# A change to a kernel

A Trainium2 kernel in raw Bass. Each change is traced through the code before it is run; then its result is given, and at the end why.

## The inputs

From the reference program:

~~~python
kernel_name = 'mk_xattn_ffn_d1_seqx_r2_a729a8'
~~~

The reference program's inputs, by name, type and shape:

~~~text
x: float32 [8, 1024, 512]
ctx_768: float32 [8, 64, 384]
L0_xattn_Wq: float32 [512, 512]
L0_xattn_bq: float32 [512]
L0_xattn_Wk: float32 [384, 512]
L0_xattn_bk: float32 [512]
L0_xattn_Wv: float32 [384, 512]
L0_xattn_bv: float32 [512]
L0_xattn_Wo: float32 [512, 512]
L0_xattn_bo: float32 [512]
L0_ffn_W1: float32 [512, 2048]
L0_ffn_b1: float32 [2048]
L0_ffn_quantum_phases: float32 [2048]
L0_ffn_quantum_weights_real: float32 [2048]
L0_ffn_quantum_weights_imag: float32 [2048]
L0_ffn_W2: float32 [2048, 512]
L0_ffn_b2: float32 [512]
~~~

## The kernel

This version passes the check below. Parts that the changes do not touch are left out, as marked.

~~~python
from contextlib import ExitStack
import math
import numpy as np
import concourse.bass as bass
from concourse import mybir
F32 = mybir.dt.float32
F32R = mybir.dt.float32r
I32 = mybir.dt.int32
ALU = mybir.AluOpType
ACT = mybir.ActivationFunctionType
AX_X = mybir.AxisListType.X
P = 128
BANKS, BANK = 8, 512
B, N, C = 8, 1024, 512
HEADS, KEYS, CK = 16, 64, 384
FF = 2048
D = C // HEADS
SCALE = float(D) ** -0.5
CLAMP = 10000.0
EPS = 1e-5
TOK = 512
TILES = B * N // TOK
TPB = N // TOK
NB = TOK // P
KC = C // P
KK = CK // P
HG = P // D
GROUPS = TILES * KC
GB = TPB * KC
SG = HG * KEYS
PAIRS = HG // 2
FC = FF // P
HALF1 = FC // 2
ROUND = 1.5 * 2.0 ** 23
TWO_PI = 2.0 * math.pi
SIN_SCALE = 6.283185
PI_DOWN = 3.1415925
PI_A = 6.28125
PI_B = float(np.float32(np.round((TWO_PI - PI_A) * 2.0 ** 20) / 2.0 ** 20))
PI_C = TWO_PI - PI_A - PI_B
LAG_A = 2
LAG_B = 3
SCORE_BUFS = 3
STAGE = 2
ACTS = LAG_B + 1
XBUFS = 2
O_BUFS = 7
M_STEP, U_STEP = 5, 7
STEPS_A = GROUPS + LAG_A + NB
LN_AT, LN_AT0 = 5, 2
LAST_AT = 12, 1
TURN_AFTER = 5
GUARDED = TILES - 2
CONSTS = 12
PAR_REDUCED = 13
S_BANKS = NB * SG // BANK
STEP_AT = (0, 5, 10, 19)
def ring(at):
    return 2 + at % 6
def pt_bank(i, j):
    return ring(STEP_AT[i % KC] + j)
def q_bank(i):
    return ring(STEP_AT[(i - 1) % KC] + 2)
def xt_bank(T, k):
    return XT0_BANKS[k] if T == 0 else ring(STEP_AT[2] + 3 + k)
def y_bank(i):
    return ring(STEP_AT[i % KC] + 3 + (2 if i == GROUPS - 2 else KC) * (i % KC == 2))
def o_bank(i):
    return ring(STEP_AT[i % KC] + 4 + KC * (i % KC == 2))
XT0_BANKS = (3, 4, 6, 7)
K_BANKS, K_STEPS = (2, 3, 7, 5), (None, None, 0, 1)
V_BANKS, V_STEPS = (2, 6, 2, 7), (None, 0, 1, 2)
SUM_STEP = 1
WO_STEPS = (3, 4, 5, 5)
M_BANK = U_BANK = 4
Y2_BANK = NB
def has_burst(i):
    return i % KC == KC - 2 and i + 2 < GROUPS
def xattn_ffn(nc, x, ctx_768, wq, bq, wk, bk, wv, bv, bv_channels, wo, bo, w1, b1, phases, w_real, w_imag,
              w2, b2, out, x1_dram, v_dram, u_dram, turn_dram):
    x_rows = x.rearrange("b (t n p) c -> (b t) p n c", n=NB, p=P)
    x1_rows = x1_dram.rearrange("(t n p) c -> t p n c", n=NB, p=P)
    out_rows = out.rearrange("b (t n p) c -> (b t) p n c", n=NB, p=P)
    stack = ExitStack()
    with stack:
        def sem(name):
            return stack.enter_context(nc.semaphore(name))
        def sems(name, n):
            return [sem(f"{name}{i}") for i in range(n)]
        def sbuf(where, name, shape, dt=F32):
            return where.enter_context(nc.sbuf_tensor(name, shape, dt))
# ... lines 92 to 114 left out
        start = ExitStack()
        wk_hi = sbuf(start, "wk_hi", [P, KK, C], F32R)
        wk_lo = sbuf(start, "wk_lo", [P, KK, C], F32R)
        wv_hi = sbuf(start, "wv_hi", [P, KK, C], F32R)
        wv_lo = sbuf(start, "wv_lo", [P, KK, C], F32R)
        v_sb = sbuf(start, "v_sb", [P, B // 2, C])
        start.close()
        assert 4 * KK * C + (B // 2) * C <= 2 * HALF1 * C
        w1a_hi = sbuf(stack, "w1a_hi", [P, HALF1, KC, P], F32R)
        w1a_lo = sbuf(stack, "w1a_lo", [P, HALF1, KC, P], F32R)
        pa = ExitStack()
        wq_hi = sbuf(pa, "wq_hi", [P, KC, C], F32R)
        wq_lo = sbuf(pa, "wq_lo", [P, KC, C], F32R)
        kt = sbuf(pa, "kt", [P, KC, B * KEYS])
        kbd_hi = sbuf(pa, "kbd_hi", [P, KC, SG], F32R)
        kbd_lo = sbuf(pa, "kbd_lo", [P, KC, SG], F32R)
        q_hi = sbuf(pa, "q_hi", [P, 2, TOK], F32R)
        q_lo = sbuf(pa, "q_lo", [P, 2, TOK], F32R)
        EARLY = 2 * KC * C + KC * B * KEYS + 2 * KC * SG + 2 * 2 * TOK
# ... lines 134 to 136 left out
        vbd_lo = sbuf(pa, "vbd_lo", [P, KC, PAIRS, P], F32R)
        prob = sbuf(pa, "prob", [P, SCORE_BUFS, NB * HG, KEYS])
        halves = sbuf(pa, "halves", [P, NB * HG, KEYS // 2])
        pt_hi = sbuf(pa, "pt_hi", [P, PAIRS, TOK], F32R)
        pt_lo = sbuf(pa, "pt_lo", [P, PAIRS, TOK], F32R)
        first = ExitStack()
        ctx_sb = sbuf(first, "ctx_sb", [P, B // 2, CK])
        ctxt_hi = sbuf(first, "ctxt_hi", [P, KK, B * KEYS], F32R)
        sbuf(first, "o_hi_end", [P, TOK])
        wk_sb = sbuf(first, "wk_sb", [P, KK, C])
        wv_sb = sbuf(first, "wv_sb", [P, KK, C])
        bv_row = sbuf(first, "bv_row", [P, C])
        first.close()
        assert 2 * KK * C <= (O_BUFS - 1) * TOK
        o_hi = sbuf(pa, "o_hi", [P, O_BUFS, TOK], F32R)
        o_lo = sbuf(pa, "o_lo", [P, O_BUFS, TOK], F32R)
        wo_hi = sbuf(pa, "wo_hi", [P, KC, C], F32R)
        second = ExitStack()
        ctxt_lo = sbuf(second, "ctxt_lo", [P, KK, B * KEYS], F32R)
        second.close()
        wo_lo = sbuf(pa, "wo_lo", [P, KC, C], F32R)
        res = sbuf(pa, "res", [P, NB, C])
        u_sb = sbuf(pa, "u_sb", [B, C])
        k_masked = sbuf(pa, "k_masked", [P, HG, KEYS])
        v_mean = sbuf(pa, "v_mean", [P, KC, B])
        mask_k = sbuf(pa, "mask_k", [P, HG])
        v_masked = sbuf(pa, "v_masked", [P, PAIRS, P])
        mask_v = sbuf(pa, "mask_v", [P, PAIRS, P])
        top = sbuf(pa, "top", [P, 2, NB * HG])
        total = sbuf(pa, "total", [P, 2, NB * HG])
        inv = sbuf(pa, "inv", [P, 2, NB * HG])
        ctx_sum = sbuf(pa, "ctx_sum", [P, KK, B])
        ctx_rest = sbuf(pa, "ctx_rest", [P, KK, B])
        bv_sb = sbuf(pa, "bv_sb", [P, KC])
        vm_hi, vm_lo = (o[:, O_BUFS - 1, :].rearrange("p (k r b) -> p k r b", k=KC, b=B) for o in (o_hi, o_lo))
        wq_raw = prob[:].rearrange("p s h k -> p (s h k)")
        pa.close()
        pb = ExitStack()
        turns = sbuf(pb, "turns", [P, 2, TOK])
        frac = sbuf(pb, "frac", [P, 2, TOK])
        hid = sbuf(pb, "hid", [P, 2, TOK])
        act_hi = sbuf(pb, "act_hi", [P, ACTS, TOK], F32R)
        act_lo = sbuf(pb, "act_lo", [P, ACTS, TOK], F32R)
        b2_row = sbuf(pb, "b2_row", [P, C])
        xn = sbuf(pb, "xn", [P, NB, C])
        assert (3 * 2 + 2 * ACTS) * TOK + C + NB * C <= EARLY
        w1b_hi = sbuf(pb, "w1b_hi", [P, FC - HALF1, KC, P], F32R)
        w1b_lo = sbuf(pb, "w1b_lo", [P, FC - HALF1, KC, P], F32R)
        w2_hi = sbuf(pb, "w2_hi", [P, FC, C], F32R)
        early = ExitStack()
        sbuf(early, "w2_lo_begin", [P, FC - 4, C])
        turned_early = sbuf(early, "turned_early", [P, 2, 2 * C])
        early.close()
        w2_lo = sbuf(pb, "w2_lo", [P, FC, C], F32R)
        pb.close()
        psum = stack.enter_context(nc.psum_tensor("psum", [P, BANKS, BANK], F32))
        const_ready = sem("const_ready")
        bq_in = sem("bq_in")
        ctx_in, kw_in, vw_in, par_in, b2_in = (sem(n) for n in ("ctx_in", "kw_in", "vw_in", "par_in", "b2_in"))
        bk_in, bv_in, bv_row_in, bo_in = (sem(n) for n in ("bk_in", "bv_in", "bv_row_in", "bo_in"))
        ctxt_psum, ctxt_hi_done, ctxt_lo_done = sem("ctxt_psum"), sem("ctxt_hi_done"), sem("ctxt_lo_done")
        ctx_sum_done = sem("ctx_sum_done")
        kv_hi_done, kv_lo_done = sem("kv_hi_done"), sem("kv_lo_done")
        kt_psum, kt_done = sem("kt_psum"), sem("kt_done")
        vn_psum, vn_done, vn_stored = sem("vn_psum"), sem("vn_done"), sem("vn_stored")
        bq_scaled = sem("bq_scaled")
        vm_psum, vm_done, vm_hi_done, vm_lo_done = (sem(n) for n in ("vm_psum", "vm_done", "vm_hi_done", "vm_lo_done"))
        u_psum, u_done, u_stored = sem("u_psum"), sem("u_done"), sem("u_stored")
        par_step, par_sin = sem("par_step"), sem("par_sin")
        x_in = sems("x_in", XBUFS)
        x0_in, x1_in = sems("x0_in", NB), sems("x1_in", NB)
        res_in, x1_stored = sems("res_in", NB), sems("x1_stored", NB)
        out_stored, last_stored = sems("out_stored", XBUFS), sem("last_stored")
        wq_in, wo_in = sems("wq_in", KC), sems("wo_in", KC)
        stage_in = sems("stage_in", STAGE)
        w_hi_done, w_lo_done = sem("w_hi_done"), sem("w_lo_done")
        v_dma = sems("v_dma", 2)
# ... lines 214 to 241 left out
        FFN_CHUNKS = len(ffn_chunks)
        w1_split = {f: SPLIT0 + n + 1 for n, (kind, f) in enumerate(ffn_chunks) if kind == "w1"}
        w2_split = {f: SPLIT0 + n + 1 for n, (kind, f) in enumerate(ffn_chunks) if kind == "w2"}
        def chunk_source(n):
            kind, f = ffn_chunks[n]
            return w1[f] if kind == "w1" else w2[f * P:(f + 1) * P, :]
        def as_chunk(n, row):
            return row.rearrange("p (k m) -> p k m", m=P) if ffn_chunks[n][0] == "w1" else row
        def chunk_home(n):
            kind, f = ffn_chunks[n]
            if kind == "w2":
                return w2_hi[:, f, :], w2_lo[:, f, :]
            return (w1a_hi[:, f], w1a_lo[:, f]) if f < HALF1 else (w1b_hi[:, f - HALF1], w1b_lo[:, f - HALF1])
        def later_chunks(j):
            return range(min(HALF1 + STAGE * j, FFN_CHUNKS), min(HALF1 + STAGE * (j + 1), FFN_CHUNKS))
        def x_loads(T):
            return 16 * ((T + 1) // XBUFS - (T >= TILES and T % XBUFS == 0))
        def normalised(T):
            return x_sb[T % XBUFS] if T < TILES else xn
        def stats_blocks(i):
            if i == 0:
                return 1, range(NB)
            T, n = divmod(i + 2 * KC, KC)
            return T, range(0 if i == 1 else n, n + 1) if T < TILES else range(0)
        def scaled_tile(i):
            T, at = divmod(i + KC, KC)
            return 1 if i == 1 else T if at == 0 and 1 < T < TILES else None
        def next_keys(i):
            if i < KC - 1:
                return 0, i + 1
            b, at = divmod(i - 1 + KC, GB)
            return (b, at) if at < KC and 0 < b < B else None
        def next_values(i):
            b, at = divmod(i - 1 if i > GB else i - 2, GB)
            return (b, at) if at < KC and 0 <= b < B else None
        def half_blocks(part):
            return range(part * NB // 2, (part + 1) * NB // 2)
        SQ = 32
        xn_squares = xn[:].rearrange("p n c -> p (n c)").rearrange("p (q n j) -> p n q j", n=NB, j=SQ)
        to_turn = xn[:].rearrange("p n c -> p (n c)").rearrange("p (k b h x) -> p h k b x", k=KC, b=NB, h=2)
        def turn_place(t, half):
            return stage[:].rearrange("p s c -> p (s c)") if t else turned_early[:, half, :]
        def turned(t, half):
            return turn_place(t, half).rearrange("p (b k x) -> p k b x", b=NB, k=KC)
        def squares_out(t, half):
            return turn_place(t, half).rearrange("p (b y) -> p b y", b=NB)
# ... lines 288 to 291 left out
        def by_square(tokens):
            return tokens.rearrange("p (n a i) -> p n a i", n=NB, a=NB)
        def ln_at(t):
            return LN_AT if t else LN_AT0
        def turn_at(t, half):
            return ln_at(t) + TURN_AFTER + (2 if t else 1) * half
        block = stack.enter_context(nc.Block())
        @block.sync
        def _(sp):
            def load_chunk(n):
                if n >= STAGE:
                    sp.wait_ge(w_lo_done, SPLIT0 + n - STAGE + 1)
                sp.dma_start(as_chunk(n, stage[:, n % STAGE, :]), chunk_source(n)).then_inc(stage_in[n % STAGE], 16)
            def load_x(t):
                if t >= XBUFS:
                    sp.wait_ge(xt_psum, KC * (t - XBUFS + 1))
                sp.dma_start(x_sb[t % XBUFS][:], x_rows[t]).then_inc(x_in[t % XBUFS], 16)
            def store_values(n):
                sp.wait_ge(vn_done, n + 1)
                sp.dma_start(v_dram[2 * n:2 * n + 2].rearrange("b k c -> (b k) c"), v_sb[:, n, :])\
                    .then_inc(vn_stored, 16)
            def load_values(b):
                sp.wait_ge(vn_stored, 16 * (b // 2 + 1))
                if b >= 2:
                    sp.wait_ge(v_masked_done, KC * (b - 1))
                for half in range(2):
                    sp.dma_start(v_in[half * KEYS:(half + 1) * KEYS, b % 2, :], v_dram[b]).then_inc(v_dma[b % 2], 16)
            for blk in range(NB):
                sp.dma_start(x_sb[0][:, blk, :], x_rows[0][:, blk, :]).then_inc(x0_in[blk], 16)
            sp.dma_start(ctx_sb[:], ctx_768.rearrange("(n b) k c -> (b k) n c", b=2)).then_inc(ctx_in, 16)
            sp.dma_start(wk_sb[:], wk.rearrange("(k p) c -> p k c", p=P)).then_inc(kw_in, 16)
            for k in range(KC):
                sp.dma_start(wq_raw[:, k * C:(k + 1) * C], wq[k * P:(k + 1) * P, :]).then_inc(wq_in[k], 16)
            sp.dma_start(wv_sb[:], wv.rearrange("(k p) c -> p k c", p=P)).then_inc(vw_in, 16)
            sp.dma_start(bv_row[:], bv.partition_broadcast(P)).then_inc(bv_row_in, 16)
            for k in range(KC):
                sp.dma_start(res[:, k, :], wo[k * P:(k + 1) * P, :]).then_inc(wo_in[k], 16)
            load_x(1)
            sp.dma_start(bo_row[:], bo.partition_broadcast(P)).then_inc(bo_in, 16)
            store_values(0)
            for b in range(2):
                load_values(b)
            for n in range(STAGE):
                load_chunk(n)
            for t in range(2, 4):
                load_x(t)
            for n in range(1, B // 2):
                store_values(n)
            sp.wait_ge(w_lo_done, 2 * KC)
            for blk in range(NB):
                sp.dma_start(res[:, blk, :], x_rows[0][:, blk, :]).then_inc(res_in[blk], 16)
            sp.wait_ge(u_done, 1)
            sp.dma_start(u_dram, u_sb[:]).then_inc(u_stored, 16)
            for n in range(TILES * NB):
                t, blk = divmod(n, NB)
                sp.wait_ge(y_done, n + 1)
                sp.dma_start(x1_rows[t][:, blk, :], res[:, blk, :]).then_inc(x1_stored[blk], 16)
                if 0 < n < TILES * NB - NB + 1:
                    t1, blk1 = divmod(n + NB - 1, NB)
                    sp.wait_ge(x1_stored[blk1], 16 * t1)
                    sp.dma_start(res[:, blk1, :], x_rows[t1][:, blk1, :]).then_inc(res_in[blk1], 16)
                if blk == 1 and t + 4 < TILES:
                    load_x(t + 4)
                if blk == 2 and t % TPB == 0 and t // TPB + 2 < B:
                    load_values(t // TPB + 2)
# ... lines 357 to 366 left out
            def store_squares(t, half):
                sp.wait_ge(turn_done, 2 * t + half + 1)
                if t:
                    sp.wait_ge(turned_in[half], 16 * t)
                for a in range(NB):
                    sp.dma_start(moved_out[half, a], squares_out(t, half)[a * SQ:(a + 1) * SQ])\
                        .then_inc(moved[half], 16)
# ... lines 374 to 402 left out
        def _(pool):
            pool.memset(ident[:], 0.0).then_inc(const_ready, 1)
            pool.wait_ge(const_ready, 1)
            pool.memset(minus_half[:], -0.5).then_inc(const_ready, 1)
            pool.wait_ge(const_ready, 2)
            pool.memset(mask_k[:], 1.0).then_inc(const_ready, 1)
            pool.wait_ge(const_ready, 3)
            pool.memset(mask_v[:], 1.0).then_inc(const_ready, 1)
            pool.wait_ge(const_ready, 4)
            pool.memset(ones[:], 1.0).then_inc(const_ready, 1)
            pool.wait_ge(const_ready, 5)
            pool.affine_select(out=ident[:], in_=ident[:], compare_op=ALU.not_equal, fill=1.0, base=0,
                               pattern=[[-1, P]], channel_multiplier=1).then_inc(const_ready, 1)
            pool.wait_ge(const_ready, 6)
            pool.affine_select(out=mask_k[:], in_=mask_k[:], compare_op=ALU.is_ge, fill=0.0, base=0,
                               pattern=[[-D, HG]], channel_multiplier=1).then_inc(const_ready, 1)
            pool.wait_ge(const_ready, 7)
            pool.affine_select(out=mask_k[:], in_=mask_k[:], compare_op=ALU.is_ge, fill=0.0, base=D - 1,
                               pattern=[[D, HG]], channel_multiplier=-1).then_inc(const_ready, 1)
            for half in range(2):
                rows = slice(half * KEYS, (half + 1) * KEYS)
                pool.wait_ge(const_ready, 8 + 2 * half)
                pool.affine_select(out=mask_v[rows], in_=mask_v[rows], compare_op=ALU.is_ge, fill=0.0,
                                   base=-D * half, pattern=[[-2 * D, PAIRS], [1, P]], channel_multiplier=0)\
                    .then_inc(const_ready, 1)
                pool.wait_ge(const_ready, 9 + 2 * half)
                pool.affine_select(out=mask_v[rows], in_=mask_v[rows], compare_op=ALU.is_ge, fill=0.0,
                                   base=D * half + D - 1, pattern=[[2 * D, PAIRS], [-1, P]],
                                   channel_multiplier=0).then_inc(const_ready, 1)
            pool.wait_ge(const_ready, CONSTS)
            def rsqrt(T):
                pool.wait_ge(eps_done, T + 1)
                if T >= 2:
                    pool.wait_ge(xn_done, T - 1)
                pool.tensor_tensor(rstd[:, T % 2, :], var_eps[:, T % 2, :], minus_half[:], ALU.pow)\
                    .then_inc(rstd_done, 1)
            def mask_keys(b, g):
                if b == 0:
                    pool.wait_ge(kt_done, g + 1)
                if b or g:
                    pool.wait_ge(kbd_lo_done, b * KC + g)
                keys = kt[:, g, b * KEYS:(b + 1) * KEYS]
                pool.tensor_tensor(k_masked[:], keys.unsqueeze(1).to_broadcast([P, HG, KEYS]),
                                   mask_k[:].unsqueeze(2).to_broadcast([P, HG, KEYS]), ALU.mult)\
                    .then_inc(k_masked_done, 1)
            def mask_values(b, g):
                if g == 0:
                    pool.wait_ge(v_dma[b % 2], 32 * (b // 2 + 1))
                if b or g:
                    pool.wait_ge(vbd_lo_done, b * KC + g)
                values = v_in[:, b % 2, g * P:(g + 1) * P]
                pool.tensor_tensor(v_masked[:], values.unsqueeze(1).to_broadcast([P, PAIRS, P]), mask_v[:], ALU.mult)\
                    .then_inc(v_masked_done, 1)
            def q_to_lo(i):
                pool.wait_ge(q_hi_done, i + 1)
                pool.tensor_tensor(q_lo[:, i % 2, :], q_full[:], q_hi[:, i % 2, :].bitcast(F32), ALU.subtract)\
                    .then_inc(q_lo_done, 1)
            def add_output_bias(t, n):
                tile = x_sb[t % XBUFS]
                if t:
                    pool.wait_ge(x_in[t % XBUFS], x_loads(TILES + t))
                else:
                    pool.wait_ge(x1_in[n], 16)
                if t == 0 and n == 0:
                    pool.wait_ge(bo_in, 16)
                pool.tensor_tensor(tile[:, n, :], tile[:, n, :], bo_row[:], ALU.add).then_inc(x1_whole, 1)
            def add_last_bias(t, n):
                tile = x_sb[t % XBUFS]
                pool.wait_ge(xn_done, TILES + t + 1)
                pool.wait_ge(x1_whole, NB * t + n + 1)
                if t == 0 and n == 0:
                    pool.wait_ge(b2_in, 16)
                pool.tensor_tensor(tile[:, n, :], tile[:, n, :], b2_row[:], ALU.add).then_inc(x_biased, 1)
            rsqrt(0)
            mask_keys(0, 0)
            q_to_lo(0)
            for i in range(GROUPS + 1):
                if i:
                    rows = prob[:, (i - 1) % SCORE_BUFS]
                    pool.wait_ge(exp_done, i)
                    if i >= 2:
                        pool.wait_ge(total_done, i - 1)
                    pool.tensor_tensor(halves[:], rows[:, :, 0:KEYS // 2], rows[:, :, KEYS // 2:KEYS], ALU.add)\
                        .then_inc(halves_done, 1)
                if scaled_tile(i):
# ... lines 488 to 492 left out
                if i:
                    pool.wait_ge(inv_done, i)
                    rows = prob[:, (i - 1) % SCORE_BUFS]
                    pool.tensor_tensor(rows, rows, inv[:, (i - 1) % 2, :].unsqueeze(2)
                                       .to_broadcast([P, NB * HG, KEYS]), ALU.mult).then_inc(prob_done, 1)
                if i < GROUPS:
                    pool.wait_ge(top_done, i + 1)
                    rows = prob[:, i % SCORE_BUFS]
                    pool.tensor_tensor(rows, rows, top[:, i % 2, :].unsqueeze(2).to_broadcast([P, NB * HG, KEYS]),
                                       ALU.subtract).then_inc(shift_done, 1)
                if i + 1 < GROUPS:
# ... lines 504 to 507 left out
            def uniform(n, rows, tile, u_row, b):
                if n:
                    pool.wait_ge(fix_out, 16 * n)
                pool.dma_start(tile, rows(x_rows)).then_inc(fix_in, 16)
                pool.dma_start(u_row, u_dram[b].partition_broadcast(P)).then_inc(fix_in, 16)
                pool.wait_ge(fix_in, 32 * (n + 1))
                pool.tensor_tensor(tile, tile, u_row.unsqueeze(1).to_broadcast([P, tile.shape[1], C]), ALU.add)\
                    .then_inc(fix_add, 1)
                pool.wait_ge(fix_add, n + 1)
                pool.dma_start(rows(x1_rows), tile).then_inc(fix_out, 16)
# ... lines 518 to 560 left out
        def _(act):
            act.dma_start(bq_sb[:], bq).then_inc(bq_in, 16)
            act.dma_start(bk_sb[:], bk).then_inc(bk_in, 16)
            for n, vector in enumerate((phases, w_real, w_imag, b1)):
                act.dma_start(par[:, n, :], vector).then_inc(par_in, 16)
            act.dma_start(bv_sb[:], bv_channels).then_inc(bv_in, 16)
            def split_hi(n):
                act.wait_ge(stage_in[n % STAGE], 16 * (n // STAGE + 1))
                act.activation(chunk_home(n)[0], as_chunk(n, stage[:, n % STAGE, :]), ACT.Copy).then_inc(w_hi_done, 1)
            def xt_to_hi(T, k, bank):
                act.wait_ge(xt_psum, T * KC + k + 1)
                act.activation(xt_hi[:, k, :], psum[:, bank, :], ACT.Copy).then_inc(xt_hi_done, 1)
# ... lines 573 to 589 left out
            def q_to_hi(i):
                act.wait_ge(q_psum, i + 1)
                if i == 0:
                    act.wait_ge(bq_scaled, 1)
                else:
                    act.wait_ge(q_lo_done, i)
                act.activation(q_full[:], psum[:, q_bank(i), :], ACT.Identity, bias=bq_sb[:, i % KC:i % KC + 1])\
                    .then_inc(q_full_done, 1)
                if i >= 2:
                    act.wait_ge(s_psum, S_BANKS * (i - 1))
                act.wait_ge(q_full_done, i + 1)
                act.activation(q_hi[:, i % 2, :], q_full[:], ACT.Copy).then_inc(q_hi_done, 1)
            def keys_to_hi(b, g):
                act.wait_ge(k_masked_done, b * KC + g + 1)
                if b:
                    act.wait_ge(s_psum, S_BANKS * ((b - 1) * GB + GB - KC + g + 1))
                act.activation(kbd_hi[:, g, :], k_masked[:].rearrange("p h k -> p (h k)"), ACT.Copy)\
                    .then_inc(kbd_hi_done, 1)
            def values_to_hi(b, g):
                act.wait_ge(v_masked_done, b * KC + g + 1)
                if b:
                    act.wait_ge(o_psum, (b - 1) * GB + GB - KC + g + 1)
                act.activation(vbd_hi[:, g], v_masked[:], ACT.Copy).then_inc(vbd_hi_done, 1)
# ... lines 613 to 616 left out
            for k in range(KK):
                act.wait_ge(ctxt_psum, k + 1)
                act.activation(ctxt_hi[:, k, :], psum[:, k, :], ACT.Copy).then_inc(ctxt_hi_done, 1)
            def weights_to_hi(hi, raw, raw_in):
                act.wait_ge(raw_in, 16)
                for k in range(KK):
                    act.activation(hi[:, k, :], raw[:, k, :], ACT.Copy).then_inc(kv_hi_done, 1)
            def keys_rows(g):
                act.wait_ge(kt_psum, g + 1)
                if g == 0:
                    act.wait_ge(bk_in, 16)
                act.activation(kt[:, g, :], psum[:, K_BANKS[g], :], ACT.Identity, bias=bk_sb[:, g:g + 1])\
                    .then_inc(kt_done, 1)
# ... lines 630 to 640 left out
            for i in range(GROUPS + LAG_A):
# ... lines 642 to 680 left out
                if i == M_STEP + 1:
                    act.wait_ge(vm_done, 1)
                    act.activation(vm_hi, v_mean[:].unsqueeze(2).to_broadcast([P, KC, P // B, B]), ACT.Copy)\
                        .then_inc(vm_hi_done, 1)
# ... lines 685 to 703 left out
            def finish(j):
                act.wait_ge(frac_done, j + 1)
                act.activation(frac[:, j % 2, :], frac[:, j % 2, :], ACT.Sin, scale=SIN_SCALE).then_inc(sin_done, 1)
                act.wait_ge(wave_done, j + 1)
                if j >= ACTS:
                    act.wait_ge(f_psum, j - ACTS + 1)
                act.activation(act_hi[:, j % ACTS, :], hid[:, j % 2, :], ACT.Relu).then_inc(act_hi_done, 1)
# ... lines 711 to 739 left out
        def _(dve):
            def layer_stats(T, blocks):
                if T and T != TILES:
                    dve.wait_ge(x_in[T % XBUFS], x_loads(T))
                if T >= 2:
                    dve.wait_ge(shift_rows_done, T - 1)
                for n in blocks:
                    if T >= TILES:
                        dve.wait_ge(x1_whole, NB * (T - TILES) + n + 1)
                    if T == 0:
                        dve.wait_ge(x0_in[n], 16)
                    dve.bn_stats(stats[:, T % 2, n, :], x_sb[T % XBUFS][:, n, :]).then_inc(stats_raw, 1)
                if NB - 1 in blocks:
                    dve.wait_ge(stats_raw, NB * (T + 1))
                    for n in range(NB):
                        last = dve.bn_aggr(mv[:, T % 2, n, :], stats[:, T % 2, n, :])
                    last.then_inc(stats_done, 1)
                    dve.wait_ge(stats_done, T + 1)
                    dve.tensor_scalar(var_eps[:, T % 2, :], mv[:, T % 2, :, 1], EPS, None, ALU.add)\
                        .then_inc(eps_done, 1)
            def layer_shift(T):
                dve.wait_ge(rstd_done, T + 1)
                dve.scalar_tensor_tensor(out=shift_rows[:, T % 2, :], in0=mv[:, T % 2, :, 0], scalar=-1.0,
                                         in1=rstd[:, T % 2, :], op0=ALU.mult, op1=ALU.mult)\
                    .then_inc(shift_rows_done, 1)
            def xt_to_lo(T, k, bank):
                dve.wait_ge(xt_hi_done, T * KC + k + 1)
                dve.tensor_tensor(xt_lo[:, k, :], psum[:, bank, :], xt_hi[:, k, :].bitcast(F32), ALU.subtract)\
                    .then_inc(xt_lo_done, 1)
            def split_lo(n):
                hi, lo = chunk_home(n)
                dve.wait_ge(w_hi_done, SPLIT0 + n + 1)
                for half in range(2):
                    if ffn_chunks[n] == ("w2", FC - 4 + 2 * half):
                        dve.wait_ge(moved[half], 16 * NB)
                dve.scalar_tensor_tensor(out=lo, in0=as_chunk(n, stage[:, n % STAGE, :]), scalar=1.0,
                                         in1=hi.bitcast(F32), op0=ALU.mult, op1=ALU.subtract).then_inc(w_lo_done, 1)
            theta, w_re, w_im, bias1 = (par[:, n, :] for n in range(4))
            def reduce_phase(dst, src, tmp, done):
                dve.tensor_scalar(tmp, src, 1.0 / TWO_PI, ROUND, ALU.mult, ALU.add).then_inc(par_step, 1)
                dve.wait_ge(par_step, done + 1)
                dve.tensor_scalar(tmp, tmp, ROUND, None, ALU.subtract).then_inc(par_step, 1)
                dve.wait_ge(par_step, done + 2)
                dve.scalar_tensor_tensor(out=dst, in0=tmp, scalar=-PI_A, in1=src, op0=ALU.mult, op1=ALU.add)\
                    .then_inc(par_step, 1)
                dve.wait_ge(par_step, done + 3)
                dve.scalar_tensor_tensor(out=dst, in0=tmp, scalar=-PI_B, in1=dst, op0=ALU.mult, op1=ALU.add)\
                    .then_inc(par_step, 1)
                dve.wait_ge(par_step, done + 4)
                dve.scalar_tensor_tensor(out=dst, in0=tmp, scalar=-PI_C, in1=dst, op0=ALU.mult, op1=ALU.add)\
                    .then_inc(par_step, 1)
                dve.wait_ge(par_step, done + 5)
# ... lines 792 to 794 left out
            for n in half_blocks(1):
                last = dve.tensor_scalar(x_sb[0][:, n, :], x_sb[0][:, n, :], rstd[:, 0, n:n + 1],
                                         shift_rows[:, 0, n:n + 1], ALU.mult, ALU.add)
            last.then_inc(xn0_done, 1)
            for k in range(KK):
                dve.wait_ge(ctxt_hi_done, k + 1)
                dve.tensor_tensor(ctxt_lo[:, k, :], psum[:, k, :], ctxt_hi[:, k, :].bitcast(F32), ALU.subtract)\
                    .then_inc(ctxt_lo_done, 1)
            def keys_to_lo(b, g):
                dve.wait_ge(kbd_hi_done, b * KC + g + 1)
                dve.tensor_tensor(kbd_lo[:, g, :], k_masked[:].rearrange("p h k -> p (h k)"),
                                  kbd_hi[:, g, :].bitcast(F32), ALU.subtract).then_inc(kbd_lo_done, 1)
            def values_to_lo(b, g):
                dve.wait_ge(vbd_hi_done, b * KC + g + 1)
                dve.tensor_tensor(vbd_lo[:, g], v_masked[:], vbd_hi[:, g].bitcast(F32), ALU.subtract)\
                    .then_inc(vbd_lo_done, 1)
            def values_rows(n):
                dve.wait_ge(vn_psum, n + 1)
                if n == 0:
                    dve.wait_ge(bv_row_in, 16)
                dve.tensor_tensor(v_sb[:, n, :], psum[:, V_BANKS[n], :], bv_row[:], ALU.add).then_inc(vn_done, 1)
            def weights_to_lo(lo, raw, hi, done):
                for k in range(KK):
                    dve.wait_ge(kv_hi_done, done + k + 1)
                    dve.tensor_tensor(lo[:, k, :], raw[:, k, :], hi[:, k, :].bitcast(F32), ALU.subtract)\
                        .then_inc(kv_lo_done, 1)
            weights_to_lo(wk_lo, wk_sb, wk_hi, 0)
            for k in range(KC):
                xt_to_lo(0, k, xt_bank(0, k))
                dve.wait_ge(w_hi_done, k + 1)
                dve.scalar_tensor_tensor(out=wq_lo[:, k, :], in0=wq_raw[:, k * C:(k + 1) * C], scalar=SCALE,
                                         in1=wq_hi[:, k, :].bitcast(F32), op0=ALU.mult, op1=ALU.subtract)\
                    .then_inc(w_lo_done, 1)
            keys_to_lo(0, 0)
            weights_to_lo(wv_lo, wv_sb, wv_hi, KK)
            dve.wait_ge(par_in, 64)
            reduce_phase(red[:, 1, :], theta, red[:, 0, :], 0)
            dve.tensor_scalar(red[:, 2, :], red[:, 1, :], math.pi / 2, None, ALU.add).then_inc(par_step, 1)
            dve.wait_ge(par_step, 6)
            reduce_phase(red[:, 7, :], red[:, 2, :], red[:, 0, :], 6)
            dve.tensor_scalar(red[:, 3, :], red[:, 1, :], PI_DOWN, -PI_DOWN, ALU.min, ALU.max)\
                .then_inc(par_step, 1)
            dve.tensor_scalar(red[:, 4, :], red[:, 7, :], PI_DOWN, -PI_DOWN, ALU.min, ALU.max)\
                .then_inc(par_step, 1)
            dve.wait_ge(par_step, PAR_REDUCED)
            dve.scalar_tensor_tensor(out=red[:, 2, :], in0=bias1, scalar=0.1, in1=red[:, 1, :], op0=ALU.mult,
                                     op1=ALU.add).then_inc(par_step, 1)
            dve.wait_ge(par_step, PAR_REDUCED + 1)
            dve.tensor_scalar(u_shift[:], red[:, 2, :], 1.0 / TWO_PI, None, ALU.mult).then_inc(par_step, 1)
            values_rows(0)
            for i in range(STEPS_A):
# ... lines 846 to 852 left out
                if 1 <= i <= GROUPS:
                    dve.wait_ge(halves_done, i)
                    if i >= 3:
                        dve.wait_ge(prob_done, i - 2)
                    dve.reduce_sum(total[:, (i - 1) % 2, :], halves[:], AX_X).then_inc(total_done, 1)
                    dve.wait_ge(total_done, i)
                    dve.reciprocal(inv[:, (i - 1) % 2, :], total[:, (i - 1) % 2, :]).then_inc(inv_done, 1)
                if i == GROUPS:
                    dve.wait_ge(square_done, S_BANKS * GROUPS)
                    dve.tensor_tensor(not_nan[:], squares[:], squares[:], ALU.is_equal).then_inc(nan_step, 1)
                    dve.wait_ge(nan_step, 1)
                    dve.tensor_reduce(row_ok[:], not_nan[:], AX_X, ALU.min).then_inc(nan_step, 1)
                if i < GROUPS:
                    if i >= SCORE_BUFS:
# ... lines 867 to 874 left out
                    if i >= 2:
                        dve.wait_ge(shift_done, i - 1)
                    dve.reduce_max(top[:, i % 2, :], prob[:, i % SCORE_BUFS], AX_X).then_inc(top_done, 1)
                if scaled_tile(i):
                    layer_shift(scaled_tile(i))
# ... lines 880 to 882 left out
                        dve.tensor_tensor(pt_lo[:, j, :], psum[:, pt_bank(i, j), :], pt_hi[:, j, :].bitcast(F32),
                                          ALU.subtract).then_inc(pt_lo_done, 1)
                if next_keys(i):
                    keys_to_lo(*next_keys(i))
                if next_values(i):
                    values_to_lo(*next_values(i))
                if i < GROUPS:
                    T, blocks = stats_blocks(i)
                    if len(blocks):
                        layer_stats(T, blocks)
                if has_burst(i):
                    for k in range(KC):
                        xt_to_lo(t + 1, k, xt_bank(t + 1, k))
                if i in V_STEPS:
                    values_rows(V_STEPS.index(i))
                if i == SUM_STEP:
                    for context, sums in ((ctxt_hi, ctx_sum), (ctxt_lo, ctx_rest)):
                        dve.reduce_sum(sums[:], context[:].bitcast(F32).rearrange("p k (b n) -> p k b n", b=B), AX_X)\
                            .then_inc(ctx_sum_done, 1)
                    dve.wait_ge(ctx_sum_done, 2)
                    dve.tensor_tensor(ctx_sum[:], ctx_sum[:], ctx_rest[:], ALU.add).then_inc(ctx_sum_done, 1)
                for k in range(KC):
                    if WO_STEPS[k] == i:
                        dve.wait_ge(w_hi_done, KC + k + 1)
                        dve.scalar_tensor_tensor(out=wo_lo[:, k, :], in0=res[:, k, :], scalar=1.0,
                                                 in1=wo_hi[:, k, :].bitcast(F32), op0=ALU.mult, op1=ALU.subtract)\
                            .then_inc(w_lo_done, 1)
                if i == M_STEP:
                    dve.wait_ge(vm_psum, 1)
                    dve.wait_ge(bv_in, 16)
                    dve.scalar_tensor_tensor(out=v_mean[:], scalar=1.0 / KEYS, op0=ALU.mult, op1=ALU.add,
                                             in0=psum[:, M_BANK, 0:KC * B].rearrange("p (k b) -> p k b", b=B),
                                             in1=bv_sb[:].unsqueeze(2).to_broadcast([P, KC, B])).then_inc(vm_done, 1)
                if i == M_STEP + 1:
                    dve.wait_ge(vm_hi_done, 1)
                    dve.tensor_tensor(vm_lo, v_mean[:].unsqueeze(2).to_broadcast([P, KC, P // B, B]),
                                      vm_hi.bitcast(F32), ALU.subtract).then_inc(vm_lo_done, 1)
                if i == U_STEP:
                    dve.wait_ge(u_psum, 1)
                    dve.tensor_copy(u_sb[:], psum[0:B, U_BANK, :]).then_inc(u_done, 1)
                if g == KC - 1 and 1 <= t <= HALF1:
                    split_lo(t - 1)
                if i == GROUPS:
                    dve.wait_ge(nan_psum, 1)
                    dve.tensor_copy(ok_count[:], psum[0:1, 0, 0:1]).then_inc(nan_count, 1)
                if i == STEPS_A - 3:
                    layer_stats(TILES, range(NB))
                    layer_shift(TILES)
                n = i - LAG_A - KC
                if 0 <= n < TILES * NB:
                    dve.wait_ge(res_in[n % NB], 16 * (n // NB + 1))
                    dve.wait_ge(y_psum, n + 1)
                    dve.tensor_tensor(res[:, n % NB, :], psum[:, y_bank(i), :], res[:, n % NB, :], ALU.add)\
                        .then_inc(y_done, 1)
            for k in range(KC):
                xt_to_lo(TILES, k, k)
            def residual(t):
                tile = x_sb[t % XBUFS]
                for n in range(NB):
                    dve.wait_ge(x_biased, NB * t + n + 1)
                    if n < NB - 1:
                        dve.wait_ge(rows_psum, (NB - 1) * t + n + 1)
                    else:
                        dve.wait_ge(f_psum, FC * (t + 1))
                    dve.tensor_tensor(tile[:, n, :], psum[:, Y2_BANK + n, :], tile[:, n, :], ALU.add)\
                        .then_inc(y2_done, 1)
            def finish(j):
                f = j % FC
                dve.wait_ge(sin_done, j + 1)
                dve.wait_ge(hid_done, j + 1)
                dve.scalar_tensor_tensor(out=hid[:, j % 2, :], in0=frac[:, j % 2, :], scalar=gain[:, f:f + 1],
                                         in1=hid[:, j % 2, :], op0=ALU.mult, op1=ALU.add).then_inc(wave_done, 1)
                dve.wait_ge(act_hi_done, j + 1)
                dve.scalar_tensor_tensor(out=act_lo[:, j % ACTS, :], in0=hid[:, j % 2, :], scalar=0.0,
                                         in1=act_hi[:, j % ACTS, :].bitcast(F32), op0=ALU.max, op1=ALU.subtract)\
                    .then_inc(act_lo_done, 1)
            dve.wait_ge(par_sin, 1)
            dve.wait_ge(par_step, PAR_REDUCED + 2)
            dve.scalar_tensor_tensor(out=red[:, 0, :], in0=red[:, 6, :], scalar=1.0, in1=w_re, op0=ALU.mult,
                                     op1=ALU.mult).then_inc(par_step, 1)
            dve.scalar_tensor_tensor(out=red[:, 2, :], in0=red[:, 5, :], scalar=1.0, in1=w_im, op0=ALU.mult,
                                     op1=ALU.mult).then_inc(par_step, 1)
            dve.wait_ge(par_step, PAR_REDUCED + 4)
            dve.scalar_tensor_tensor(out=red[:, 0, :], in0=red[:, 0, :], scalar=1.0, in1=red[:, 2, :], op0=ALU.mult,
                                     op1=ALU.add).then_inc(par_step, 1)
            dve.wait_ge(par_step, PAR_REDUCED + 5)
            dve.scalar_tensor_tensor(out=gain[:], in0=red[:, 0, :], scalar=0.1, in1=w_im, op0=ALU.mult,
                                     op1=ALU.mult).then_inc(par_step, 1)
            dve.wait_ge(par_step, PAR_REDUCED + 6)
            for j in range(TILES * FC):
# ... lines 973 to 976 left out
                if j >= 2:
                    dve.wait_ge(wave_done, j - 1)
                dve.tensor_scalar(frac[:, j % 2, :], turns[:, j % 2, :], ROUND, ROUND, ALU.add, ALU.subtract)\
                    .then_inc(whole_done, 1)
                if f == FC - 1 and t + 1 < TILES:
# ... lines 982 to 1013 left out
        def _(pe):
            def product(o, stationary, moving, first=True, last=True):
                (a_hi, a_lo), (b_hi, b_lo) = stationary, moving
                pe.matmul(o, a_hi, b_hi, start=first, stop=False)
                pe.matmul(o, a_hi, b_lo, start=False, stop=False)
                return pe.matmul(o, a_lo, b_hi, start=False, stop=last)
            def transposes(T, k, bank):
                for blk in range(NB):
                    m = pe.transpose(psum[:, bank, blk * P:(blk + 1) * P],
                                     normalised(T)[:, blk, k * P:(k + 1) * P], ident[:])
                m.then_inc(xt_psum, 1)
            def queries(i):
                t, g = divmod(i, KC)
                for k in range(KC):
                    if g == 0:
                        pe.wait_ge(xt_lo_done, t * KC + k + 1)
                    cols = slice(g * P, (g + 1) * P)
                    m = product(psum[:, q_bank(i), :], (wq_hi[:, k, cols], wq_lo[:, k, cols]),
                                (xt_hi[:, k, :], xt_lo[:, k, :]), k == 0, k == KC - 1)
                m.then_inc(q_psum, 1)
            def keys(g):
                cols = slice(g * P, (g + 1) * P)
                for k in range(KK):
                    m = product(psum[:, K_BANKS[g], :], (wk_hi[:, k, cols], wk_lo[:, k, cols]),
                                (ctxt_hi[:, k, :], ctxt_lo[:, k, :]), k == 0, k == KK - 1)
                m.then_inc(kt_psum, 1)
            def values(n):
                rows = slice(n * P, (n + 1) * P)
                for k in range(KK):
                    m = product(psum[:, V_BANKS[n], :], (ctxt_hi[:, k, rows], ctxt_lo[:, k, rows]),
                                (wv_hi[:, k, :], wv_lo[:, k, :]), k == 0, k == KK - 1)
                m.then_inc(vn_psum, 1)
            pe.wait_ge(const_ready, CONSTS)
            pe.wait_ge(ctx_in, 16)
            for k in range(KK):
                for n in range(B // 2):
                    m = pe.transpose(psum[:, k, n * P:(n + 1) * P], ctx_sb[:, n, k * P:(k + 1) * P], ident[:])
                m.then_inc(ctxt_psum, 1)
            pe.wait_ge(xn_done, 1)
            pe.wait_ge(xn0_done, 1)
            for k in range(KC):
                transposes(0, k, xt_bank(0, k))
            pe.wait_ge(ctxt_lo_done, KK)
            pe.wait_ge(kv_lo_done, KK)
            keys(0)
            pe.wait_ge(xt_lo_done, 1)
            keys(1)
            pe.wait_ge(w_lo_done, KC)
            queries(0)
            pe.wait_ge(kv_lo_done, 2 * KK)
            pe.wait_ge(kt_done, 1)
            values(0)
            for i in range(STEPS_A):
                t, g = divmod(i, KC)
                late = i - LAG_A
                if i < GROUPS:
                    pe.wait_ge(q_lo_done, i + 1)
                    if t % TPB == 0:
                        pe.wait_ge(kbd_lo_done, (t // TPB) * KC + g + 1)
                    for blk in range(NB):
                        half, at = divmod(blk, BANK // SG)
                        if i and at == 0:
                            pe.wait_ge(square_done, S_BANKS * (i - 1) + half + 1)
                        toks = slice(blk * P, (blk + 1) * P)
# ... lines 1078 to 1110 left out
                if has_burst(i):
# ... lines 1112 to 1114 left out
                    if t == 1:
                        pe.wait_ge(vm_done, 1)
                    elif t:
                        pe.wait_ge(y_done, i - LAG_A - KC)
# ... lines 1119 to 1123 left out
                    transposes(t + 1, 2, xt_bank(t + 1, 2))
                    pe.wait_ge(pt_lo_done, PAIRS * late + 1)
                    transposes(t + 1, 3, xt_bank(t + 1, 3))
                if i in K_STEPS:
                    if i == 1:
                        pe.wait_ge(q_full_done, 1)
                    keys(K_STEPS.index(i))
                if i in V_STEPS:
                    if i == 1:
                        pe.wait_ge(vn_done, 1)
                    elif i == 2:
                        pe.wait_ge(pt_lo_done, PAIRS)
                    values(V_STEPS.index(i))
                if i == M_STEP:
                    pe.wait_ge(q_full_done, i + 1)
                    pe.wait_ge(ctx_sum_done, 3)
                    for k in range(KC):
                        for kk in range(KK):
                            m = pe.matmul(psum[:, M_BANK, k * B:(k + 1) * B], wv_sb[:, kk, k * P:(k + 1) * P],
                                          ctx_sum[:, kk, :], start=kk == 0, stop=kk == KK - 1)
                    m.then_inc(vm_psum, 1)
                n = i - LAG_A - KC
                if 0 <= n < TILES * NB:
                    if n == 0:
                        pe.wait_ge(w_lo_done, 2 * KC)
                    if i < GROUPS:
                        if g < 2:
                            pe.wait_ge(q_full_done, i + 1)
                        elif has_burst(i):
                            pe.wait_ge(pt_lo_done, PAIRS * (late + 1))
                        elif i == GROUPS - 2:
                            pe.wait_ge(o_lo_done, late)
                    elif i == GROUPS + LAG_A:
                        pe.wait_ge(pt_lo_done, PAIRS * GROUPS)
                    elif i > GROUPS + LAG_A:
# ... lines 1159 to 1189 left out
                if i == GROUPS:
                    pe.wait_ge(nan_step, 2)
                    pe.matmul(psum[0:1, 0, 0:1], row_ok[:], ones[:], start=True, stop=True).then_inc(nan_psum, 1)
            def second(j):
                t, f = divmod(j, FC)
# ... lines 1195 to 1232 left out
def kernel(x, ctx_768, L0_xattn_Wq, L0_xattn_bq, L0_xattn_Wk, L0_xattn_bk, L0_xattn_Wv, L0_xattn_bv, L0_xattn_Wo,
# ... lines 1234 to 1237 left out
    def by_channel(v):
        return np.asarray(v).reshape(-1, P).T
# ... lines 1240 to 1249 left out
    for name, a in laid_out.items():
        a = np.ascontiguousarray(a)
        arrays[f"in_{name}"] = a
        args.append(nc.dram_tensor(f"in_{name}", a.shape, mybir.dt.from_np(a.dtype), kind="ExternalInput").ap())
    out = nc.dram_tensor("out", (B, N, C), F32, kind="ExternalOutput").ap()
    x1_dram = nc.dram_tensor("x1_dram", (B * N, C), F32, kind="Internal").ap()
    v_dram = nc.dram_tensor("v_dram", (B, KEYS, C), F32, kind="Internal").ap()
    u_dram = nc.dram_tensor("u_dram", (B, C), F32, kind="Internal").ap()
    turn_dram = nc.dram_tensor("turn_dram", (2, NB, P // NB, NB, 2 * C // NB), F32, kind="Internal").ap()
# ... lines 1259 to 1262 left out
~~~

## The check

Each version is built for the chip and then run in the instruction-level simulator with its race detector on. The run must end, and the outputs must be finite and agree with the reference within bounds. A version can fail by a data race, a semaphore race, a deadlock, NaN or inf, wrong values, a read of memory that it has not written, or a refusal by the build. The simulator fills memory that was never written with NaN and refuses most reads of bytes that still belong to an earlier tile.

## Change 1, to the kernel above

~~~diff
--- before.py
+++ after.py
@@ -51,7 +51,7 @@
 LAST_AT = 12, 1
 TURN_AFTER = 5
 GUARDED = TILES - 2
-CONSTS = 12
+CONSTS = 15
 PAR_REDUCED = 13
 S_BANKS = NB * SG // BANK
 STEP_AT = (0, 5, 10, 19)
@@ -70,8 +70,8 @@
 XT0_BANKS = (3, 4, 6, 7)
 K_BANKS, K_STEPS = (2, 3, 7, 5), (None, None, 0, 1)
 V_BANKS, V_STEPS = (2, 6, 2, 7), (None, 0, 1, 2)
-SUM_STEP = 1
 WO_STEPS = (3, 4, 5, 5)
+MEAN_BANK = 5
 M_BANK = U_BANK = 4
 Y2_BANK = NB
 def has_burst(i):
@@ -165,8 +165,8 @@
         top = sbuf(pa, "top", [P, 2, NB * HG])
         total = sbuf(pa, "total", [P, 2, NB * HG])
         inv = sbuf(pa, "inv", [P, 2, NB * HG])
-        ctx_sum = sbuf(pa, "ctx_sum", [P, KK, B])
-        ctx_rest = sbuf(pa, "ctx_rest", [P, KK, B])
+        ctx_mean = sbuf(pa, "ctx_mean", [P, KK, B])
+        pick = sbuf(pa, "pick", [P, 2])
         bv_sb = sbuf(pa, "bv_sb", [P, KC])
         vm_hi, vm_lo = (o[:, O_BUFS - 1, :].rearrange("p (k r b) -> p k r b", k=KC, b=B) for o in (o_hi, o_lo))
         wq_raw = prob[:].rearrange("p s h k -> p (s h k)")
@@ -195,7 +195,7 @@
         ctx_in, kw_in, vw_in, par_in, b2_in = (sem(n) for n in ("ctx_in", "kw_in", "vw_in", "par_in", "b2_in"))
         bk_in, bv_in, bv_row_in, bo_in = (sem(n) for n in ("bk_in", "bv_in", "bv_row_in", "bo_in"))
         ctxt_psum, ctxt_hi_done, ctxt_lo_done = sem("ctxt_psum"), sem("ctxt_hi_done"), sem("ctxt_lo_done")
-        ctx_sum_done = sem("ctx_sum_done")
+        ctx_mean_psum, ctx_mean_done = sem("ctx_mean_psum"), sem("ctx_mean_done")
         kv_hi_done, kv_lo_done = sem("kv_hi_done"), sem("kv_lo_done")
         kt_psum, kt_done = sem("kt_psum"), sem("kt_done")
         vn_psum, vn_done, vn_stored = sem("vn_psum"), sem("vn_done"), sem("vn_stored")
@@ -328,13 +328,13 @@
                 sp.dma_start(res[:, k, :], wo[k * P:(k + 1) * P, :]).then_inc(wo_in[k], 16)
             load_x(1)
             sp.dma_start(bo_row[:], bo.partition_broadcast(P)).then_inc(bo_in, 16)
+            load_x(2)
             store_values(0)
             for b in range(2):
                 load_values(b)
             for n in range(STAGE):
                 load_chunk(n)
-            for t in range(2, 4):
-                load_x(t)
+            load_x(3)
             for n in range(1, B // 2):
                 store_values(n)
             sp.wait_ge(w_lo_done, 2 * KC)
@@ -429,6 +429,11 @@
                 pool.affine_select(out=mask_v[rows], in_=mask_v[rows], compare_op=ALU.is_ge, fill=0.0,
                                    base=D * half + D - 1, pattern=[[2 * D, PAIRS], [-1, P]],
                                    channel_multiplier=0).then_inc(const_ready, 1)
+            pool.wait_ge(const_ready, CONSTS - 3)
+            pool.memset(pick[:], 1.0 / KEYS).then_inc(const_ready, 1)
+            for half in range(2):
+                pool.wait_ge(const_ready, CONSTS - 2 + half)
+                pool.memset(pick[half * KEYS:(half + 1) * KEYS, 1 - half:2 - half], 0.0).then_inc(const_ready, 1)
             pool.wait_ge(const_ready, CONSTS)
             def rsqrt(T):
                 pool.wait_ge(eps_done, T + 1)
@@ -825,6 +830,10 @@
                 dve.scalar_tensor_tensor(out=wq_lo[:, k, :], in0=wq_raw[:, k * C:(k + 1) * C], scalar=SCALE,
                                          in1=wq_hi[:, k, :].bitcast(F32), op0=ALU.mult, op1=ALU.subtract)\
                     .then_inc(w_lo_done, 1)
+                if k == 0:
+                    dve.wait_ge(ctx_mean_psum, 1)
+                    dve.tensor_copy(ctx_mean[:].rearrange("p k b -> p (k b)"), psum[:, MEAN_BANK, 0:KK * B])\
+                        .then_inc(ctx_mean_done, 1)
             keys_to_lo(0, 0)
             weights_to_lo(wv_lo, wv_sb, wv_hi, KK)
             dve.wait_ge(par_in, 64)
@@ -895,12 +904,6 @@
                         xt_to_lo(t + 1, k, xt_bank(t + 1, k))
                 if i in V_STEPS:
                     values_rows(V_STEPS.index(i))
-                if i == SUM_STEP:
-                    for context, sums in ((ctxt_hi, ctx_sum), (ctxt_lo, ctx_rest)):
-                        dve.reduce_sum(sums[:], context[:].bitcast(F32).rearrange("p k (b n) -> p k b n", b=B), AX_X)\
-                            .then_inc(ctx_sum_done, 1)
-                    dve.wait_ge(ctx_sum_done, 2)
-                    dve.tensor_tensor(ctx_sum[:], ctx_sum[:], ctx_rest[:], ALU.add).then_inc(ctx_sum_done, 1)
                 for k in range(KC):
                     if WO_STEPS[k] == i:
                         dve.wait_ge(w_hi_done, KC + k + 1)
@@ -910,9 +913,8 @@
                 if i == M_STEP:
                     dve.wait_ge(vm_psum, 1)
                     dve.wait_ge(bv_in, 16)
-                    dve.scalar_tensor_tensor(out=v_mean[:], scalar=1.0 / KEYS, op0=ALU.mult, op1=ALU.add,
-                                             in0=psum[:, M_BANK, 0:KC * B].rearrange("p (k b) -> p k b", b=B),
-                                             in1=bv_sb[:].unsqueeze(2).to_broadcast([P, KC, B])).then_inc(vm_done, 1)
+                    dve.tensor_tensor(v_mean[:], psum[:, M_BANK, 0:KC * B].rearrange("p (k b) -> p k b", b=B),
+                                      bv_sb[:].unsqueeze(2).to_broadcast([P, KC, B]), ALU.add).then_inc(vm_done, 1)
                 if i == M_STEP + 1:
                     dve.wait_ge(vm_hi_done, 1)
                     dve.tensor_tensor(vm_lo, v_mean[:].unsqueeze(2).to_broadcast([P, KC, P // B, B]),
@@ -929,13 +931,14 @@
                     layer_stats(TILES, range(NB))
                     layer_shift(TILES)
                 n = i - LAG_A - KC
+                if n == TILES * NB - 1:
+                    for k in range(KC):
+                        xt_to_lo(TILES, k, k)
                 if 0 <= n < TILES * NB:
                     dve.wait_ge(res_in[n % NB], 16 * (n // NB + 1))
                     dve.wait_ge(y_psum, n + 1)
                     dve.tensor_tensor(res[:, n % NB, :], psum[:, y_bank(i), :], res[:, n % NB, :], ALU.add)\
                         .then_inc(y_done, 1)
-            for k in range(KC):
-                xt_to_lo(TILES, k, k)
             def residual(t):
                 tile = x_sb[t % XBUFS]
                 for n in range(NB):
@@ -1053,12 +1056,18 @@
             pe.wait_ge(xn0_done, 1)
             for k in range(KC):
                 transposes(0, k, xt_bank(0, k))
+            for n in range(B // 2):
+                for k in range(KK):
+                    m = pe.matmul(psum[:, MEAN_BANK, k * B + 2 * n:k * B + 2 * n + 2],
+                                  ctx_sb[:, n, k * P:(k + 1) * P], pick[:], start=True, stop=True)
+            m.then_inc(ctx_mean_psum, 1)
             pe.wait_ge(ctxt_lo_done, KK)
             pe.wait_ge(kv_lo_done, KK)
             keys(0)
             pe.wait_ge(xt_lo_done, 1)
             keys(1)
             pe.wait_ge(w_lo_done, KC)
+            pe.wait_ge(ctx_mean_done, 1)
             queries(0)
             pe.wait_ge(kv_lo_done, 2 * KK)
             pe.wait_ge(kt_done, 1)
@@ -1136,11 +1145,10 @@
                     values(V_STEPS.index(i))
                 if i == M_STEP:
                     pe.wait_ge(q_full_done, i + 1)
-                    pe.wait_ge(ctx_sum_done, 3)
                     for k in range(KC):
                         for kk in range(KK):
                             m = pe.matmul(psum[:, M_BANK, k * B:(k + 1) * B], wv_sb[:, kk, k * P:(k + 1) * P],
-                                          ctx_sum[:, kk, :], start=kk == 0, stop=kk == KK - 1)
+                                          ctx_mean[:, kk, :], start=kk == 0, stop=kk == KK - 1)
                     m.then_inc(vm_psum, 1)
                 n = i - LAG_A - KC
                 if 0 <= n < TILES * NB:
~~~

### Trace

1. The hunks in order.
 - `CONSTS` goes from 12 to 15. `SUM_STEP` goes, and `MEAN_BANK = 5` appears.
 - `ctx_sum`/`ctx_rest` become `ctx_mean` [P,3,8] and `pick` [P,2].
 - Semaphore `ctx_sum_done` is replaced by `ctx_mean_psum` and `ctx_mean_done`.
 - SP: `load_x(2)` moves ahead of `store_values(0)`, and `load_x(3)` stays after the chunk loads.
 - Pool: three memsets on `pick`.
 - DVE: a copy of bank 5 into `ctx_mean` after k == 0. The sums at step 1 are gone, and `v_mean` loses its 1/KEYS factor.
 - DVE: `xt_to_lo(TILES, k, k)` moves before the last residual add.
 - PE: twelve matmuls into bank 5, a wait before `queries(0)`, one wait fewer at `M_STEP`, and `ctx_mean` as the moving operand.

2. `const_ready`: five memsets give 5, three selects give 8, and the half loop gives 10 and then 12. The new code waits `CONSTS - 3` = 12 and its memset gives 13. Half 0 waits 13 and gives 14, and half 1 waits 14 and gives 15. Each Pool write to `pick` therefore waits on the completion of the one before, which matters because the eight Q7 cores are not ordered by program order. PE waits 15 before anything reads `pick`. The count closes.

3. Contents of `pick`: half 0 zeroes rows 0..63 of column 1, and half 1 zeroes rows 64..127 of column 0. Column 0 holds 1/64 on rows 0..63, column 1 on rows 64..127. `ctx_sb` is loaded as `"(n b) k c -> (b k) n c"` with b=2, so rows 0..63 of slice n are batch 2n and the rest are batch 2n+1. The output columns `k*B + 2*n` and +1 match those batches.

4. Space and aliasing: `ctx_rest` had 24 floats and `pick` has 2, so the pool shrinks. Both new buffers lie after the overlays `first` and `second`, which lie within the `o_hi` to `wo_lo` range, so no start-up buffer shares their bytes. Semaphores grow by one net; the full total cannot be formed from the printed lines.

5. Is the new matmul legal and its input ready? The stationary operand is a [128,128] fp32 slice, the moving one [128,2] fp32, and the output two fp32 columns in PSUM. `pe.wait_ge(ctx_in, 16)` stands earlier on PE. Every matmul has start=True. In "PSUM — Partial Sum Buffer" the Trainium skill says this clears bits over the bank and not data, so columns written by the preceding eleven stay; none accumulates later. `ctx_sb` occupies floats 0..1535 of `o_hi`, slots 0..2. Its next writer is an `o_hi` split in the hidden ACT lines. Its data comes from score-loop matmuls, which PE issues after these; PE matmuls complete in program order.

6. Who else uses bank 5? `ctxt` transposes use 0..2, and `XT0_BANKS` is 3,4,6,7. `keys(0)` is in 2 and `keys(1)` in 3. `q_bank(0)` = ring(19+2) = 2+3 = 5, so `queries(0)` overwrites the means. Could it do so before DVE has read them? `pe.wait_ge(ctx_mean_done, 1)` stands directly before `queries(0)` and is raised by the copy itself. `keys(3)` in bank 5 comes at step 1. No collision in bank 5.

7. Deadlock at start-up? DVE waits `ctx_mean_psum` after `xt_to_lo(0,0)` and `wq_lo[0]`. PE reaches the means after `const_ready`, `ctx_in`, `xn_done`, `xn0_done` and the transposes. The DVE contribution, `xn0_done`, is raised before. PE then waits `ctxt_lo_done` 3 and `kv_lo_done` 3, both raised earlier on DVE. `xt_lo_done` 1 precedes the copy, and `w_lo_done` 4 follows a copy that needs only PE work already issued. There is no cycle. The copy reads 24 contiguous fp32 columns, laid out as k*8+b, which is the layout of `ctx_mean`.

8. The removed sums read `ctxt_hi` and `ctxt_lo`. The PE wait on `ctx_sum_done` 3 covered the moving operand, now covered by the earlier `ctx_mean_done` wait on the same queue. Did it also free bank 4 at step 5? `q_bank(5)` = ring(2) = 4, and its ACT reader is covered by `q_full_done` 6. The DVE read of bank 4 in the burst of step 2, `xt_bank(1,1)` = ring(14) = 4, comes later than the old sum, so the old wait never covered it; `queries(5)` already wrote that bank after it. `wo_lo` overwrites `ctxt_lo` from step 3 on DVE, after `values_rows(3)` at step 2 waited `vn_psum` 4. That order remains.

9. Arithmetic: the old form was (Wv·sum)/64 + bv and the new one is Wv·mean + bv. 1/64 is a power of two. The new `tensor_tensor` has one PSUM input and one SBUF input, fp32 out to SBUF, shape [P,4,8]. `vm_psum` and `bv_in` waits are kept.

10. `load_x(2)`: it waits `xt_psum` >= 4 and then overwrites `x_sb[0]`. Tile 0's readers are the stats and the in-place normalisation, both before `xn_done`/`xn0_done`, and then the transposes that raise `xt_psum`. Does reaching `xt_psum` 4 need any SP load queued behind it? `x0_in`, `ctx_in` and the weight loads are all earlier in the SP stream. `store_values(0)` comes later and feeds only `v_dram`. `x_in[0]` gets its first 16 from this load, and `x_loads(2)` = 16. `load_x(3)` waits 8, and tile 1 was loaded by `load_x(1)` before. This is sound.

11. Moved `xt_to_lo(TILES, k, k)`: TILES = 16, GROUPS = 64, STEPS_A = 70, so n == 63 falls at i = 69. It now waits `xt_hi_done` 65..68 before the add that raises `y_done` 64. Does any producer of those values need `y_done` 64? Tile 16 is x1 of tile 0, stored long before; `layer_stats(TILES)` and `layer_shift(TILES)` run at i = 67. Transposes go to banks 0..3, while the last y bank is ring(5+3) = 4, so neither needs the other's bank. The PE place of these transposes, the ACT code before `xt_to_hi` for tile 16, and `layer_rows` are left out, so a hidden wait on `y_done` 64 cannot be excluded.

12. The reverse question: `xt_lo_done` 68 no longer implies that the last y in bank 4 has been read. `Y2_BANK` = 4, so the FFN's second product writes bank 4. The product needs `act_lo` of step 0, which DVE makes in `finish` after the whole loop, hence after the bank 4 read. The body of `second` is left out, but its data passes through that DVE work. `res` for the last block is stored by SP after `y_done` 64, and the move does not change that wait. `xt_lo` itself was last read by `queries(63)`, which PE issued before the tile 16 transposes.

13. Weighing: the riskiest new access is the mean in bank 5, shared with `q_bank(0)`; `pe.wait_ge(ctx_mean_done, 1)` closes it. The largest remaining doubt is a hang at i = 69 through hidden waits, and the printed bank and data dependencies give no cause for one. The forecast is that the version passes.

Verdict before the run: it passes the check (chance of passing: 84 in 100).

### Result

The version passed the check. It also gave the right result on a Trainium2 chip.

## Why change 1 passed

A near version failed with a data race:

~~~text
RaceCondition: Serialization hazard (Pool instruction with Q7 core 0 writing SBUF partitions 64-79 then Pool instruction with Q7 core 4 writing SBUF partitions 64-79): the earlier instruction is Pool instruction #17 and engine Pool is only synchronized with Pool instructions through #16 when the current instruction issues; two Q7 cores both reading, or both writing, the same 16 SBUF partitions at the same time can corrupt data and hang the Pool engine (seen on trn2 hardware). Make the Pool engine wait for the earlier instruction's completion before it issues the current one.
Earlier instruction:
[cut]
~~~

From that version to this one:

~~~diff
--- before.py
+++ after.py
@@ -430,4 +430,5 @@
                                    base=D * half + D - 1, pattern=[[2 * D, PAIRS], [-1, P]],
                                    channel_multiplier=0).then_inc(const_ready, 1)
+            pool.wait_ge(const_ready, CONSTS - 3)
             pool.memset(pick[:], 1.0 / KEYS).then_inc(const_ready, 1)
             for half in range(2):
~~~

The easiest place to break is the seam between the mask selects and the new `pick` memsets on Pool. The last `mask_v[rows]` select covers partitions 64 to 127. Its cores count from its start partition, so core 0 writes 64-79. `pool.memset(pick[:], 1.0 / KEYS)` starts at partition 0, so core 4 writes those same partitions. The two tiles differ, yet two cores meet on one group of 16 partitions.

`pool.wait_ge(const_ready, CONSTS - 3)` waits for 12, the value the last select raises, so the memset issues only after that select completes. The near version lacks just this line. Its message names core 0 then core 4, both writing 64-79, with Pool synchronized only through the instruction before the earlier one. The operands are cut off, but the pair is this select and this memset: the near version has a wait between every other two consecutive Pool instructions in this setup, and adding only this wait removed the fault.

The rule comes from the message. The Trainium skill's GPSIMD reference supports its basis: consecutive Pool instructions are no barrier between cores. The later waits, 13 and 14, order the half memsets in the same way.

Elsewhere, `pe.wait_ge(ctx_mean_done, 1)` keeps `queries(0)` off bank 5 until the copy has read it.

The trace in hindsight. The forecast was right. Step 2 decided it: waits 12, 13 and 14 precede the three memsets, and PE waits for 15. It gave the uncoordinated cores as the reason, though not that a start at partition 64 shifts the core map, and step 13 ranked bank 5 as riskier.

Recounting gives `q_bank(0)` = 5, `q_bank(5)` = 4, `x_loads(2)` = 16 and the last add at i = 69 with `y_bank` 4.

Steps 5, 11 and 12 rested partly on left-out lines: the ACT split into `o_hi`, the place of the tile 16 transposes, and `second`. The pass settles the doubt about a hidden wait on `y_done` 64, and the unsummed space and semaphore totals of step 4. The chip result was also right.

To carry over. When a Pool instruction is added next to one whose operand starts at another partition, count the Q7 cores from each start. If two cores meet on the same 16 partitions, check for a wait on the earlier one's completion, even when the tiles differ.
